# Ordering of the bank-opening matmul and of the output tiles in the TensorE stream of a four-layer conditional residual kernel

A Trainium2 kernel in raw Bass, reviewed for correctness before it was run.

## The reference

~~~python
import numpy as np
import jax
import jax.numpy as jnp
def _softmax(x, axis=-1):
    return jax.nn.softmax(x, axis=axis)
def _gelu(x):
    return jax.nn.gelu(x, approximate=True)
def _silu(x):
    return jax.nn.silu(x)
def _sigmoid(x):
    return jax.nn.sigmoid(x)
def _layernorm(x, axis=-1, eps=1e-05):
    m = jnp.mean(x, axis=axis, keepdims=True)
    v = jnp.var(x, axis=axis, keepdims=True)
    return (x - m) / jnp.sqrt(v + eps)
def _scatter_add(tgt, idx, src, axis=0):
    return tgt.at[idx].add(src)
def _segment_sum(src, seg, n):
    return jax.ops.segment_sum(src, seg, n)
kernel_name = 'mk_cond_resid_d4_seqx_r4_c98ce7'
def setup_inputs(seed: int=0):
    np.random.seed(seed)
    _w = jnp.asarray
    def _rec_inputs():
        import jax
        import jax.numpy as jnp
        _rk = jax.random.key(seed)
        x = -7.109e-05 + 0.9999 * jax.random.normal(jax.random.fold_in(_rk, 1), (32, 64, 1024), jnp.float32)
        _lenS = 64 - jax.random.randint(jax.random.fold_in(_rk, 7), (32,), 0, max(1, 64 // 4) + 1, jnp.int32)
        _lenS2 = 64 - jax.random.randint(jax.random.fold_in(_rk, 8), (32,), 0, max(1, 64 // 4) + 1, jnp.int32)
        itok_B_0_15 = jax.random.randint(jax.random.fold_in(_rk, 11), (32,), 0, 16, jnp.int32)
        itok_B_0_2 = jax.random.randint(jax.random.fold_in(_rk, 12), (32,), 0, 3, jnp.int32)
        itok_B_0_7 = jax.random.randint(jax.random.fold_in(_rk, 13), (32,), 0, 8, jnp.int32)
        return (x, itok_B_0_15, itok_B_0_2, itok_B_0_7)
    x, itok_B_0_15, itok_B_0_2, itok_B_0_7 = _rec_inputs()
    def _L0_cond_setup():
        import jax, jax.numpy as jnp
        import numpy as np
        B, C, T = (64, 64, 1024)
        S, D = (16, 64)
        key = jax.random.key(seed)
        k1, k2, k3 = jax.random.split(key, 3)
        x = jax.random.normal(k1, (B, C, T), dtype=jnp.float32)
        condition = jax.random.randint(k2, (B,), 0, S, dtype=jnp.int64)
        bound = float(np.sqrt(6.0 / C))
        weights = jax.random.uniform(k3, (S, C, D), dtype=jnp.float32, minval=-bound, maxval=bound)
        return {'x': x, 'condition': condition, 'weights': weights}
    _L0_cond_all = _L0_cond_setup()
    _L0_cond_in = {k: v for k, v in _L0_cond_all.items() if k in ('weights',)}
    del _L0_cond_all
    def _L1_cond_setup():
        import jax, jax.numpy as jnp
        import numpy as np
        SCALING = 16.0 / 16
        key = jax.random.key(seed)
        k1, k2, k3, k4, k5 = jax.random.split(key, 5)
        B, S, D_IN, D_OUT, R, N_ADPT = (8, 512, 1024, 1024, 16, 16)
        x = jax.random.normal(k1, (B, S, D_IN), dtype=jnp.float32)
        adapter_indices = jax.random.randint(k2, (B,), 0, N_ADPT, dtype=jnp.int32)
        W = jax.random.normal(k3, (D_IN, D_OUT), dtype=jnp.float32) * 0.02
        lora_A = jax.random.normal(k4, (N_ADPT, D_IN, R), dtype=jnp.float32) * 0.02
        lora_B = jax.random.normal(k5, (N_ADPT, R, D_OUT), dtype=jnp.float32) * 0.02
        return {'x': x, 'adapter_indices': adapter_indices, 'W': W, 'lora_A': lora_A, 'lora_B': lora_B}
    _L1_cond_all = _L1_cond_setup()
    _L1_cond_in = {k: v for k, v in _L1_cond_all.items() if k in ('W', 'lora_A', 'lora_B')}
    del _L1_cond_all
    def _L2_cond_setup():
        import jax, jax.numpy as jnp
        import numpy as np
        B, S, D_IN, D_OUT = (4, 512, 1024, 1024)
        R, NUM_LABELERS = (32, 5)
        LORA_SCALING = 16 / 32
        key = jax.random.key(seed)
        k1, k2, k3, k4, k5 = jax.random.split(key, 5)
        x = jax.random.normal(k1, (B, S, D_IN), dtype=jnp.float32)
        labeler_index = jax.random.randint(k2, (B,), 0, NUM_LABELERS, dtype=jnp.int64)
        W = jax.random.normal(k3, (D_OUT, D_IN), dtype=jnp.float32) * 0.02
        lora_A = jax.random.normal(k4, (NUM_LABELERS, D_IN, R), dtype=jnp.float32) * 0.02
        lora_B_w = jax.random.normal(k5, (D_OUT, R), dtype=jnp.float32) * 0.02
        return {'x': x, 'labeler_index': labeler_index, 'W': W, 'lora_A': lora_A, 'lora_B_w': lora_B_w}
    _L2_cond_all = _L2_cond_setup()
    _L2_cond_in = {k: v for k, v in _L2_cond_all.items() if k in ('W', 'lora_A', 'lora_B_w')}
    del _L2_cond_all
    def _L3_cond_setup():
        import jax, jax.numpy as jnp
        import numpy as np
        TOP_K = 2
        LANG_BIAS = 5.0
        SCALING = 32.0 / 16.0
        LANGUAGE_PAD_ID = -1
        key = jax.random.key(seed)
        ks = jax.random.split(key, 6)
        B, T, D, O, E, R = (4, 512, 1024, 1024, 8, 16)
        x = jax.random.normal(ks[0], (B, T, D), dtype=jnp.float32)
        language_ids = jax.random.randint(ks[1], (B,), 0, E).astype(jnp.int64)
        W = jax.random.normal(ks[2], (O, D), dtype=jnp.float32) * (1.0 / np.sqrt(D))
        Wr = jax.random.normal(ks[3], (E, D), dtype=jnp.float32) * (1.0 / np.sqrt(D))
        A = jax.random.normal(ks[4], (E, R, D), dtype=jnp.float32) * (1.0 / np.sqrt(D))
        Bm = jax.random.normal(ks[5], (O, R), dtype=jnp.float32) * 0.0
        Bm = jnp.broadcast_to(Bm, (E, O, R)) + jax.random.normal(ks[5], (E, O, R), dtype=jnp.float32) * 0.02
        return {'x': x, 'language_ids': language_ids, 'W': W, 'Wr': Wr, 'A': A, 'B': Bm}
    _L3_cond_all = _L3_cond_setup()
    _L3_cond_in = {k: v for k, v in _L3_cond_all.items() if k in ('W', 'Wr', 'A', 'B')}
    del _L3_cond_all
    return {'x': x, 'itok_B_0_15': itok_B_0_15, 'itok_B_0_2': itok_B_0_2, 'itok_B_0_7': itok_B_0_7, 'L0_cond_weights': _L0_cond_in['weights'], 'L1_cond_W': _L1_cond_in['W'], 'L1_cond_lora_A': _L1_cond_in['lora_A'], 'L1_cond_lora_B': _L1_cond_in['lora_B'], 'L2_cond_W': _L2_cond_in['W'], 'L2_cond_lora_A': _L2_cond_in['lora_A'], 'L2_cond_lora_B_w': _L2_cond_in['lora_B_w'], 'L3_cond_W': _L3_cond_in['W'], 'L3_cond_Wr': _L3_cond_in['Wr'], 'L3_cond_A': _L3_cond_in['A'], 'L3_cond_B': _L3_cond_in['B']}
def reference(x, itok_B_0_15, itok_B_0_2, itok_B_0_7, L0_cond_weights, L1_cond_W, L1_cond_lora_A, L1_cond_lora_B, L2_cond_W, L2_cond_lora_A, L2_cond_lora_B_w, L3_cond_W, L3_cond_Wr, L3_cond_A, L3_cond_B):
    import jax
    import jax.numpy as jnp
    def _L0_cond_ref(x, condition, weights):
        import jax, jax.numpy as jnp
        import numpy as np
        B, C, T = (64, 64, 1024)
        S, D = (16, 64)
        W = weights[condition]
        return jnp.einsum('bct,bcd->bdt', x, W)
    def _L1_cond_ref(x, adapter_indices, W, lora_A, lora_B):
        import jax, jax.numpy as jnp
        import numpy as np
        SCALING = 16.0 / 16
        base_out = jnp.einsum('bsi,io->bso', x, W)
        A = lora_A[adapter_indices]
        Bm = lora_B[adapter_indices]
        xr = jnp.einsum('bsi,bir->bsr', x, A)
        lora_out = jnp.einsum('bsr,bro->bso', xr, Bm)
        return base_out + lora_out * SCALING
    def _L2_cond_ref(x, labeler_index, W, lora_A, lora_B_w):
        import jax, jax.numpy as jnp
        import numpy as np
        B, S, D_IN, D_OUT = (4, 512, 1024, 1024)
        R, NUM_LABELERS = (32, 5)
        LORA_SCALING = 16 / 32
        base = jnp.einsum('bsi,oi->bso', x, W)
        labelers_A = lora_A[labeler_index]
        low = jnp.einsum('bsi,bir->bsr', x, labelers_A)
        delta = jnp.einsum('bsr,or->bso', low, lora_B_w) * LORA_SCALING
        return base + delta
    def _L3_cond_ref(x, language_ids, W, Wr, A, B):
        import jax, jax.numpy as jnp
        import numpy as np
        TOP_K = 2
        LANG_BIAS = 5.0
        SCALING = 32.0 / 16.0
        LANGUAGE_PAD_ID = -1
        base = jnp.einsum('btd,od->bto', x, W)
        E = Wr.shape[0]
        logits = jnp.einsum('btd,ed->bte', x.astype(jnp.float32), Wr.astype(jnp.float32))
        expert_targets = language_ids
        valid = expert_targets >= 0
        tgt = jnp.where(valid, expert_targets, 0)
        bias = jax.nn.one_hot(tgt, E, dtype=logits.dtype) * LANG_BIAS
        bias = jnp.where(valid[:, None], bias, 0.0)
        logits = logits + bias[:, None, :]
        topw, topi = jax.lax.top_k(logits, TOP_K)
        weights = jax.nn.softmax(topw, axis=-1)
        gates = jnp.sum(jax.nn.one_hot(topi, E, dtype=weights.dtype) * weights[..., None], axis=-2)
        gates = gates.astype(x.dtype)
        h = jnp.einsum('btd,erd->bter', x, A)
        lora_out = jnp.einsum('bter,bte,eor->bto', h, gates, B)
        return base + SCALING * lora_out
    x = x + _L0_cond_ref(x, itok_B_0_15, L0_cond_weights)
    x = x + _L1_cond_ref(x, itok_B_0_15, L1_cond_W, L1_cond_lora_A, L1_cond_lora_B)
    x = x + _L2_cond_ref(x, itok_B_0_2, L2_cond_W, L2_cond_lora_A, L2_cond_lora_B_w)
    x = x + _L3_cond_ref(x, itok_B_0_7, L3_cond_W, L3_cond_Wr, L3_cond_A, L3_cond_B)
    return x
_drawn_inputs = setup_inputs
def setup_inputs(seed=0):
    import zlib
    import numpy as np
    out = dict(_drawn_inputs(seed))
    spreads = {}
    factors = {'L2_cond_lora_A': 2.927, 'L2_cond_lora_B_w': 2.919}
    for name, (base, spread) in spreads.items():
        noise = np.random.default_rng([zlib.crc32(name.encode()), seed]).standard_normal(out[name].shape)
        drawn = base * np.exp(spread * noise) if base else spread * noise
        out[name] = jnp.asarray(drawn.astype(out[name].dtype))
    for name, factor in factors.items():
        out[name] = (out[name] * factor).astype(out[name].dtype)
    return out
~~~

## The kernel before

This version failed with a data race:

~~~text
RaceCondition: Single-core race (core 0)
WRITE(b1s0_161) without proper synchronization with prior op READ(w1t1_hi_112) which is PE instruction #1363, but this WRITE is only synchronized with PE instructions through #1362. The current op is SDMA packets on HWDGE queue of SP (qSPDynamicHW) engines 0,1,2,3,4,5,6,7,8,9,10,11,12,13,14,15 (#68 on engine 0).
Prior Instruction I-4231 :  PE Matmult wait:S[s_ml]>=1 out=[dt.float32@bank3_set:[[512, 128], [1, 512]]] in=[dt.float32r@b11_hi_57_set:[[2048, 128], [1, 512]], dt.float32r@w1t1_hi_112_set:[[1024, 128], [1, 128]]] start_tensor_calc=True stop_tensor_calc=True tile_size=(128, 128) tile_position=(0, 0) 
Current Instruction I-365 :  SP DMACopy out=[dt.float32@b1s0_161_set:[[1224, 48], [1, 1160]], R64[SP_bcreg0_lo:SP_bcreg0_hi]] in=[dt.float32@b1scr_set:R[SP_tmp_363][[1320, 48], [1, 1160]], R64[SP_bcreg0_lo:SP_bcreg0_hi]] queue=qSPDynamicHW mode=Copy oob_is_err=True cce_op=AluOpType.bypass single_packet=False ant_dge_precooked=True  update:S[s_b1s0]+=16
~~~

Parts that the change does not touch are left out, as marked.

~~~python
from contextlib import ExitStack
import concourse.bass as bass
from concourse import mybir
F32 = mybir.dt.float32
F32R = mybir.dt.float32r
I32 = mybir.dt.int32
U32 = mybir.dt.uint32
ALU = mybir.AluOpType
ACT = mybir.ActivationFunctionType
P = 128
BANK = 512
LANG_BIAS = 5.0
SCALE2 = 16 / 32
SCALE3 = 32.0 / 16.0
def cond_resid_kernel(nc, x, idx_adapter, idx_labeler, idx_language, w0, w1, a1, w2, a2, b2, w3, b3, out):
    B, T, D = out.shape
    _, NA, _, R1 = a1.shape
    _, NL, _, R2 = a2.shape
    E = w3.shape[2] - D - b3.shape[0]
    R3 = b3.shape[0] // E
    K = D // P
    PER = P // T
    NB = B // PER
    assert PER == 2 and K == 8 and D == 2 * BANK and E * R3 == P and NB % 2 == 0
    ER = E * R3
    C3 = ER + E
    A2C = NL * R2
    EC = C3 + A2C
    XC = D + EC
    SC = C3 + PER * (R2 + R1)
    SEG1 = 3 * R1
    SEG2 = 4 * R2
    LORA = NA * R1 // P
    ROWS = LORA + K
    F3C = 3 * P
    WIDTH_A = [F3C, F3C, D - 2 * F3C + C3]
    LABELERS = [range(3, NL), range(0), range(0, 3)]
    WIDTH = [w + R2 * len(n) for w, n in zip(WIDTH_A, LABELERS)]
    ORDER = [2, 0, 1]
    ACC_A = 3 * (K + 1)
    ACC_B = 3 * ROWS
    def f32(ap):
        return ap.bitcast(F32)
    def above(engine, semaphore, value):
        if not isinstance(value, int) or value > 0:
            engine.wait_ge(semaphore, value)
    def held(engine, value):
# ... lines 48 to 52 left out
    BASE = 16512
# ... lines 54 to 64 left out
    EY = [Y0, Y0 + 8 * K * WIDTH[0], Y0 + 8 * K * (WIDTH[0] + WIDTH[1])]
    W2S = pair("w2s", [P, K, D], X0)
    KH = K // 2
    HALF = 4 * KH * BANK
    MR = [at("mr_left", [P, K, BANK], F32, X0 + 2 * HALF), at("mr_right", [P, K, BANK], F32, X0)]
    TR = [at(f"tr{n + 1}", [P, KH, BANK], F32, X0 + (4 + n) * HALF) for n in range(4)]
    LOW = dict(b11=X0 + 2 * HALF, b21=X0 + 3 * HALF, b22=X0 + HALF, **{f"t{n + 1}": X0 + (4 + n) * HALF for n in range(4)})
    HIGH = dict(b11=EY[2], t1=EY[2] + HALF, t2=EY[0], b21=EY[0] + HALF, t3=EY[0] + 2 * HALF,
                b22=EY[1], t4=EY[1] + HALF)
    MO = {n: (at(f"{n}_hi", [P, KH, BANK], F32R, HIGH[n]), at(f"{n}_lo", [P, KH, BANK], F32R, LOW[n])) for n in HIGH}
    RAWOF = dict(b11=MR[0][:, 0:KH, :], b21=MR[0][:, KH:K, :], b22=MR[1][:, KH:K, :],
                 **{f"t{n + 1}": TR[n][:, :, :] for n in range(4)})
    b1stage = [pair(f"b1stage{n}", [P, BANK], X0 + 5 * HALF + 4096 * n) for n in range(3 * LORA)]
    EX = [pair(f"e{c}", [P, K, WIDTH[c]], EY[c]) for c in range(3)]
    G = [pair(f"g{c}", [P, K, WIDTH_A[c]], at_) for c, at_ in enumerate((EY[1], Z0, EY[0]))]
# ... lines 80 to 83 left out
    TBA = at("tba", [P, K, A2C], F32, Z0)
    TBC = at("tbc", [P, K, C3], F32, Z0 + 4 * K * A2C)
    W1T = [pair("w1t0", [P, K, P], Z0 + 27136), pair("w1t1", [P, K, P], Z0 + 18944)]
    raw = [at(f"raw{n}", [P, K, P], F32, R0 + 4096 * n) for n in range(2)]
    bdraw = [at(f"bdraw{s}", [P, P], F32, R0 + 8192 + 512 * s) for s in range(2)]
    BD = [pair(f"bd{s}", [P, P], R0 + 9216 + 1024 * s) for s in range(2)]
# ... lines 90 to 119 left out
    XN = (small("xn_hi", [P, SC], F32R), small("xn_lo", [P, SC], F32R))
    GHT = [(small(f"ght{s}_hi", [P, P], F32R), small(f"ght{s}_lo", [P, P], F32R)) for s in range(2)]
# ... lines 122 to 125 left out
    S = pair("s", [P, K, SC], EY[2] + 2 * HALF)
    CS = pair("cs", [P, KH, P], EY[0] + 3 * HALF)
    B3 = pair("b3", [P, D], EY[1] + 2 * HALF)
    b3raw = at("b3raw", [P, D], F32, EY[1] + 2 * HALF + 4 * D)
    assert EY[1] + 2 * HALF + 8 * D <= EY[2] and EY[2] + 2 * HALF + 8 * K * SC <= Z0
    B1C = D + C3 + PER * R2
    after_a2 = Z0 + 4 * K * A2C
    DS = pair("ds", [P, KH, P], after_a2 + 4 * B1C)
# ... lines 134 to 141 left out
    XA = W1T[0]
    XB = pair("xb", [P, K, P], X0)
# ... lines 144 to 149 left out
    XM = [[wide(CS[z][:, :, :]) for z in range(2)], [wide(XB[z][:, 0:KH, :]) for z in range(2)]]
    with ExitStack() as ctx:
        bank = [ctx.enter_context(nc.psum_tensor(f"bank{n}", [P, BANK], F32)) for n in range(8)]
        def sem(name):
            return ctx.enter_context(nc.semaphore(name))
        b1scr = nc.dram_tensor("b1scr", (NA, 3, R1, XC), F32).ap()
        b2scr = nc.dram_tensor("b2scr", (SEG2, D + C3), F32).ap()
# ... lines 157 to 208 left out
        s_xnh = sem("s_xnh")
        s_xnl = sem("s_xnl")
        s_wide = sem("s_wide")
        s_cp = sem("s_cp")
# ... lines 213 to 232 left out
        NP = NB // 2
        LAST = ROWS - 1 - LORA
        OPS = 6
        PRODUCTS = 7
        PRODUCT = {n: i + 1 for i, n in enumerate(("p1", "p5", "p6", "p2", "p7", "p3", "p4"))}
        SPLIT_HI = {n: i + 1 for i, n in enumerate(("b11", "t1", "t2a", "b21a", "t3a", "t2b", "b21b", "t3b", "b22", "t4"))}
        SPLIT_LO = {n: i + 1 for i, n in enumerate(("b11", "t1a", "t2a", "b21a", "t1b", "t2b", "b21b", "t3a", "t3b", "b22", "t4"))}
        FRONT, BACK, WHOLE = slice(0, KH - 1), slice(KH - 1, KH), slice(0, KH)
# ... lines 241 to 251 left out
        TILES = ((0, 0), (0, 1), (1, 1), (1, 0))
        BA, BB, BC, BD_, YB, RT = 0, 1, 2, 3, 4, 6
        Z1, Z2 = slice(SC, SC + P), slice(SC + P, SC + 2 * P)
        BETWEEN = {(0, 6): (8, 9, 10, 11), (0, 7): (12, 13, 14, 15), (1, 4): (16, 17, 18, 19), (1, 5): (20, 21, 22, 23)}
        WARM = 18
        OUTER = 6
        COLUMN = [0, F3C, 2 * F3C]
# ... lines 259 to 263 left out
        IDENTITIES = [("g", n) if kind else ("w", n) for n in range(K) for kind in ((0, 1) if n >= 2 * F3C // P else (0,))] \
            + [("g", K + k) for k in range(3)] + [("g", 2 * K + 3 + k) for k in range(3)]
        DIAG = {it: n + 1 for n, it in enumerate(IDENTITIES)}
# ... lines 267 to 271 left out
        def _(sp):
# ... lines 273 to 277 left out
            def load_chunk(m):
                c = ORDER[m]
                for h in range(2):
                    if m == 2 and h == 0:
                        sp.wait_ge(s_g3l, 2 * K)
                    ks = slice(4 * h, 4 * h + 4)
# ... lines 284 to 292 left out
            def load_rows(r, u, src):
                if isinstance(r, int) and r < 2:
                    sp.wait_ge(s_g3l, 3 * K)
                else:
# ... lines 297 to 320 left out
            sp.wait_ge(s_idx, 48)
            def index(tile, n, count):
                return sp.value_load(tile[0:1, bass.ds(n, 1)], min_val=0, max_val=count - 1)
            def load_w0(b, s):
                for h in range(PER):
# ... lines 326 to 351 left out
            load_b1s(1, 1)
            def pair_io(p, last):
                if not last:
                    for s in range(2):
                        sp.wait_ge(s_idx, 48)
# ... lines 357 to 362 left out
                for n, (s, c) in enumerate(TILES):
# ... lines 364 to 368 left out
                    sp.dma_start(orows[bass.ds(2 * p + s, 1)].rearrange("a t d -> (a t) d")[:, c * BANK:(c + 1) * BANK], ost[n][:, :]
                                 ).then_inc(s_st[n], 16)
                    if n % 2 and not last:
                        done = held(sp, 4 * p + n + 1)
                        sp.wait_ge(s_idx, 48)
# ... lines 374 to 376 left out
            with sp.Fori(1, NP - 1) as p:
                pair_io(p, False)
            pair_io(NP - 1, True)
            for n in range(4):
                sp.wait_ge(s_st[n], 16 * NP)
        @block.gpsimd
        def _(pool):
# ... lines 384 to 481 left out
            right_of(3, KH - 1)
            def pair_sums(p, last):
                r11, r12, r21 = raw[0][:, 0:KH, :], raw[0][:, KH:K, :], raw[1][:, 0:KH, :]
                pool.wait_ge(s_raw[0], 16 * p + 16 * (ROWS // 2 + 1))
                pool.wait_ge(s_opl, OPS * p + 2)
                nc.gpsimd.tensor_tensor(tmp[:, :, :], tmp[:, :, :], r11, ALU.subtract).then_inc(s_sum, 1)
                if isinstance(p, int) and p == 0:
                    select(1)
                pool.wait_ge(s_opl, OPS * p + 3)
                nc.gpsimd.tensor_tensor(tmp[:, :, :], r12, tmp[:, :, :], ALU.subtract).then_inc(s_sum, 1)
                pool.wait_ge(s_opl, OPS * p + 4)
                nc.gpsimd.tensor_tensor(r21, r11, r21, ALU.subtract).then_inc(s_sum, 1)
                if not last:
                    select(2 * p + 2)
                    first_sum(p + 1)
# ... lines 497 to 500 left out
            with pool.Fori(1, NP - 1) as p:
                pair_sums(p, False)
            pair_sums(NP - 1, True)
        @block.scalar
        def _(act):
# ... lines 506 to 514 left out
            def w1_hi(r, u):
                if not (isinstance(r, int) and r == 0):
                    act.wait_ge(s_acc, ACC_A + 3 * (r - 1))
                if isinstance(r, int) and r < LORA:
                    act.wait_ge(s_raw[u], 16)
                else:
                    act.wait_ge(s_diag1, r - LORA + 1)
                nc.scalar.activation(W1T[u][0][:, :, :], raw[u][:, :, :], ACT.Copy).then_inc(s_w1h, 1)
            act.wait_ge(s_tab, 1)
            nc.scalar.activation(ex[:, :], ex[:, :], ACT.Exp).then_inc(s_tab, 1)
# ... lines 525 to 536 left out
            for m, c in enumerate(ORDER):
                w = WIDTH_A[c]
                for ob in range(K + 1):
                    for g in BETWEEN.get((m, ob), ()):
                        g_hi(g)
                    if m == 2 and ob in (1, 2):
                        part = A2PART[ob - 1]
                        ls, at_ = LABELERS[part], WIDTH_A[part]
                        act.wait_ge(s_a2, 16)
                        nc.scalar.activation(EX[part][0][:, :, at_:].rearrange("p k (l r) -> p l k r", r=R2),
                                             a2raw[:, ls[0]:ls[-1] + 1], ACT.Copy).then_inc(s_a2h, 1)
                    if m == 2 and ob == K - 1:
                        act.wait_ge(s_a2l, 2)
                        w1_hi(0, 0)
                    if ob == K and m > 0:
                        act.wait_ge(s_b2st, 16 * m)
                    act.wait_ge(s_acc, n + 1)
# ... lines 554 to 583 left out
            def split_hi(name, ks):
                nc.scalar.activation(MO[name][0][:, ks, :], RAWOF[name][:, ks, :], ACT.Copy).then_inc(s_mh, 1)
            def operand_hi(dst, src):
                nc.scalar.activation(dst, src, ACT.Copy).then_inc(s_oph, 1)
            def left_hi(p):
                act.wait_ge(s_raw[0], 16 * p + 16 * (ROWS // 2 + 1))
                above(act, s_add, 3 * p)
                operand_hi(XA[0][:, :, :], raw[0][:, :, :])
            def xn_hi(b, to):
                act.wait_ge(s_nar, b + 1)
# ... lines 594 to 607 left out
            def xm_hi(slot, src):
                nc.scalar.activation(XM[slot][0], src[:, :], ACT.Copy).then_inc(s_xmh, 1)
            def pair_hi(p, last):
                b0, b1 = 2 * p, 2 * p + 1
                first = isinstance(p, int) and p == 0
                made = PRODUCTS * p
                act.wait_ge(s_sum, 4 * p + 1)
                if not first:
                    act.wait_ge(s_mix, 4 * p - 1)
                operand_hi(CS[0][:, :, :], tmp[:, :, :])
                if first:
                    act.wait_ge(s_tr, formed(2, KH - 1))
                    split_hi("t2", BACK)
                    split_hi("b21", BACK)
                act.wait_ge(s_sum, 4 * p + 2)
                if not first:
                    act.wait_ge(s_st[0], 16 * p)
                    act.wait_ge(s_st[1], 16 * p)
# ... lines 626 to 629 left out
                act.wait_ge(s_raw[1], 16 * p + 16 * (ROWS // 2 + 1))
                if first:
                    act.wait_ge(s_tr, formed(3, KH - 1))
                else:
# ... lines 634 to 636 left out
                operand_hi(XB[0][:, :, :], raw[1][:, :, :])
                if first:
                    split_hi("t3", BACK)
                h2_t(b0, 0)
# ... lines 641 to 643 left out
                operand_hi(CS[0][:, :, :], raw[1][:, 0:KH, :])
                if first:
                    split_hi("b22", WHOLE)
                exp_of(b0)
                xn_hi(b1, YB)
                act.wait_ge(s_sum, 4 * p + 3)
                operand_hi(XB[0][:, 0:KH, :], tmp[:, :, :])
                if first:
                    split_hi("t4", WHOLE)
                ght_hi(b0, 0)
                if first:
                    act.wait_ge(s_b3, 16)
                    nc.scalar.activation(B3[0][:, :], b3raw[:, :], ACT.Copy).then_inc(s_b3h, 1)
# ... lines 657 to 659 left out
                h2_t(b1, 1)
                if not last:
                    left_hi(p + 1)
                act.wait_ge(s_wide, made + PRODUCT["p3"])
                xm_hi(1, bank[BD_])
                exp_of(b1)
                if not last:
                    xn_hi(b0 + 2, YB + 1)
                ght_hi(b1, 1)
# ... lines 669 to 680 left out
            act.wait_ge(s_rd, 3 * KH)
            split_hi("b11", WHOLE)
            act.wait_ge(s_tr, formed(1, KH - 1))
            split_hi("t1", WHOLE)
# ... lines 685 to 698 left out
            with act.Fori(1, NP - 1) as p:
                pair_hi(p, False)
            pair_hi(NP - 1, True)
        @block.vector
        def _(dve):
            V = nc.vector
# ... lines 705 to 710 left out
            def w1_lo(r, u):
                dve.wait_ge(s_w1h, r + 1)
                lo(W1T[u][1][:, :, :], raw[u][:, :, :], W1T[u][0][:, :, :], s_w1l)
            V.memset(ex[:, :], 0.0).then_inc(s_tab, 1)
            for n, (k, lo_, hi_) in enumerate(W2PIECES):
# ... lines 716 to 723 left out
            for m, c in enumerate(ORDER):
                w = WIDTH_A[c]
                for ob in range(K + 1):
                    for g in BETWEEN.get((m, ob), ()):
                        g_lo(g)
                    if m == 2 and ob in (1, 2):
                        part = A2PART[ob - 1]
                        ls, at_ = LABELERS[part], WIDTH_A[part]
                        dve.wait_ge(s_a2h, ob)
                        lo(EX[part][1][:, :, at_:].rearrange("p k (l r) -> p l k r", r=R2), a2raw[:, ls[0]:ls[-1] + 1],
                           EX[part][0][:, :, at_:].rearrange("p k (l r) -> p l k r", r=R2), s_a2l)
                    if m == 2 and ob == K - 1:
                        w1_lo(0, 0)
                    dve.wait_ge(s_acch, n + 1)
# ... lines 738 to 787 left out
            def split_lo(name, ks, hi_count):
                dve.wait_ge(s_mh, hi_count)
                lo(MO[name][1][:, ks, :], RAWOF[name][:, ks, :], MO[name][0][:, ks, :], s_ml)
            def operand_lo(dst, src, hi, count):
                dve.wait_ge(s_oph, count)
                lo(dst, src, hi, s_opl)
            def left_lo(p):
                operand_lo(XA[1][:, :, :], raw[0][:, :, :], XA[0][:, :, :], OPS * p + 1)
            def xn_lo(b, to):
                dve.wait_ge(s_xnh, b + 1)
                lo(XN[1][:, :], bank[to][:, 0:SC], XN[0][:, :], s_xnl)
            def xm_lo(slot, src, count):
                dve.wait_ge(s_xmh, count)
# ... lines 801 to 804 left out
            STEPS = 13
            NARROW_STEPS = 2
# ... lines 807 to 850 left out
            def gates(b, s, steps):
                nar = bank[RT + s]
                dve.wait_ge(s_ex, b + 1)
                steps.then(V.tensor_scalar(den[:, :], ex[:, :], 1.0, 1.0 / SCALE3, ALU.add, ALU.mult))
                steps.hold()
                steps.then(V.reciprocal(gw[:, 0:1], den[:, :]))
                steps.hold()
                steps.then(V.tensor_tensor(gw[:, 1:2], gw[:, 0:1], ex[:, :], ALU.mult))
                steps.hold()
                for m in range(2):
                    steps.then(V.tensor_scalar(gm[:, m, :], iota[:, :], topf[:, m:m + 1], gw[:, m:m + 1], ALU.is_equal, ALU.mult))
                steps.hold()
                steps.then(V.tensor_tensor(gate[:, :], gm[:, 0, :], gm[:, 1, :], ALU.add))
                steps.hold()
                V.tensor_tensor(gh[:, :, :], nar[:, 0:ER].rearrange("p (e r) -> p e r", e=E),
                                gate[:, :].unsqueeze(2).to_broadcast([P, E, R3]), ALU.mult).then_inc(s_gh, 1)
            def pair_lo(p, last):
                b0, b1 = 2 * p, 2 * p + 1
                first = isinstance(p, int) and p == 0
                made, ops = PRODUCTS * p, OPS * p
                steps = Steps(p, 2 * STEPS * p)
                operand_lo(CS[1][:, :, :], tmp[:, :, :], CS[0][:, :, :], ops + 2)
                if first:
                    dve.wait_ge(s_tr, formed(4, KH - 1))
                    split_lo("t2", BACK, SPLIT_HI["t2b"])
                first_low_rank(b0, 0, steps)
                operand_lo(DS[1][:, :, :], tmp[:, :, :], DS[0][:, :, :], ops + 3)
                if first:
                    split_lo("b21", BACK, SPLIT_HI["b21b"])
                second_low_rank(b0, 0, steps)
                operand_lo(XB[1][:, :, :], raw[1][:, :, :], XB[0][:, :, :], ops + 4)
                if first:
                    dve.wait_ge(s_tr, formed(3, KH - 1))
                    split_lo("t3", FRONT, SPLIT_HI["t3a"])
                route(b0, 0, steps)
                operand_lo(CS[1][:, :, :], raw[1][:, 0:KH, :], CS[0][:, :, :], ops + 5)
                dve.wait_ge(s_wide, made + PRODUCT["p6"])
                dve.wait_ge(s_cp, 2 * p + 1)
                V.tensor_tensor(bank[BB][:, :], bank[BB][:, :], held_p1[:, :], ALU.add).then_inc(s_add, 1)
                if first:
                    split_lo("t3", BACK, SPLIT_HI["t3b"])
                dve.wait_ge(s_add, 3 * p + 1)
                dve.wait_ge(s_cp, 2 * p + 2)
                V.tensor_tensor(bank[BD_][:, :], bank[BB][:, :], held_p5[:, :], ALU.add).then_inc(s_add, 1)
                gates(b0, 0, steps)
                if first:
                    split_lo("b22", WHOLE, SPLIT_HI["b22"])
                xn_lo(b1, YB)
                operand_lo(XB[1][:, 0:KH, :], tmp[:, :, :], XB[0][:, 0:KH, :], ops + 6)
                first_low_rank(b1, 1, steps)
                ght_lo(b0, 0)
                if first:
                    split_lo("t4", WHOLE, SPLIT_HI["t4"])
                second_low_rank(b1, 1, steps)
                dve.wait_ge(s_wide, made + PRODUCT["p7"])
                V.tensor_tensor(bank[BC][:, :], bank[BB][:, :], held_p5[:, :], ALU.add).then_inc(s_add, 1)
                xm_lo(0, bank[BA], 4 * p + 1)
                if first:
                    dve.wait_ge(s_b3h, 1)
                    lo(B3[1][:, :], b3raw[:, :], B3[0][:, :], s_b3l)
                route(b1, 1, steps)
                if not last:
                    left_lo(p + 1)
                xm_lo(1, bank[BD_], 4 * p + 2)
                gates(b1, 1, steps)
                if not last:
                    xn_lo(b0 + 2, YB + 1)
                ght_lo(b1, 1)
                xm_lo(0, bank[BC], 4 * p + 3)
                xm_lo(1, bank[BB], 4 * p + 4)
                for n in (1, 3):
                    dve.wait_ge(s_y, 4 * p + n + 1)
                    V.tensor_copy(ost[n][:, :], bank[YB + 1][:, :]).then_inc(s_yd, 1)
            rows_raw(ROWS - 1, 1)
            dve.wait_ge(s_tr, formed(1, KH - 1))
            split_lo("b11", WHOLE, SPLIT_HI["b11"])
            dve.wait_ge(s_tr, formed(2, KH - 2))
            split_lo("t1", FRONT, SPLIT_HI["t1"])
            dve.wait_ge(s_s0h, 1)
            lo(S[1][:, :, 0:C3], TBC[:, :, :], S[0][:, :, 0:C3], s_s0l)
            left_lo(0)
            dve.wait_ge(s_tr, formed(4, KH - 2))
            split_lo("t2", FRONT, SPLIT_HI["t2a"])
            split_lo("b21", FRONT, SPLIT_HI["b21a"])
            dve.wait_ge(s_b2st, 16 * 3)
            V.memset(f32(h1c[:, :]), 0.0).then_inc(s_z, 1)
            dve.wait_ge(s_tr, formed(2, KH - 1))
            split_lo("t1", BACK, SPLIT_HI["t1"])
            xn_lo(0, YB)
            dve.wait_ge(s_z, 1)
            dve.wait_ge(s_cst, E + 4)
            pair_lo(0, False)
            with dve.Fori(1, NP - 1) as p:
                pair_lo(p, False)
            pair_lo(NP - 1, True)
        @block.tensor
        def _(pe):
            TERMS = ((0, 0), (0, 1), (1, 0))
            def product(to, ob, c, ks):
                w = WIDTH_A[c]
                for k in ks:
                    if ob < K:
                        terms = [(W2S[a][:, k, ob * P:(ob + 1) * P], z) for a, z in TERMS]
                    else:
                        terms = [(B2X[z][:, k, :], z) for z in range(2)]
                    for n, (lhs, z) in enumerate(terms):
                        ins = nc.tensor.matmul(to[:, 0:w], lhs, G[c][z][:, k, 0:w], start=(k == 0 and n == 0),
                                               stop=(k == K - 1 and n == len(terms) - 1), skip_group_check=True)
                return ins
            pe.wait_ge(s_id, 2)
            for _ in range(WARM):
                nc.tensor.transpose(bank[7][:, 0:P], ident[:, :], ident[:, :])
            for k in range(K):
                pe.wait_ge(s_g3l, k + 1)
                pe.wait_ge(s_w2l, k + 2 if k else 1)
                for ob in range(OUTER):
                    if k == 0 and ob == K // 2:
                        pe.wait_ge(s_w2l, 2)
                    ins = product(bank[ob], ob, ORDER[0], [k])
                    if k == K - 1:
                        ins.then_inc(s_acc, 1)
            n = OUTER
            for m, c in enumerate(ORDER):
                for ob in range(OUTER if m == 0 else 0, K + 1):
                    if m > 0 and ob == 0:
                        pe.wait_ge(s_g3l, K * (m + 1))
                    if m == 0 and ob == K:
                        pe.wait_ge(s_b2l, 2)
                    pe.wait_ge(s_accl, n - 5)
                    product(bank[n % 6], ob, c, range(K)).then_inc(s_acc, 1)
                    n += 1
            def rows(r, u):
                for j, c in enumerate(ORDER):
                    if j == 0:
                        pe.wait_ge(s_w1l, r + 1)
                    if isinstance(r, int) and r == 0:
                        pe.wait_ge(s_accl, ACC_A - 2 + j)
                    elif isinstance(r, int) and LORA <= r < 2 + LORA:
                        pe.wait_ge(s_accl, ACC_A + 3 * (r - 2) + j + 1)
                    elif not isinstance(r, int):
                        if j == 0:
                            pe.wait_ge(s_rd, 3 * r + (3 - 3 * (2 + LORA)))
                        else:
                            pe.wait_ge(s_ra, 4 * r + (2 * j - 4 * (2 + LORA)))
                    for k in range(K):
                        for a, z in TERMS:
                            ins = nc.tensor.matmul(stage_bank(u, j)[:, 0:WIDTH[c]], W1T[u][a][:, k, :], EX[c][z][:, k, :],
                                                   start=(k == 0 and (a, z) == TERMS[0]), stop=(k == K - 1 and (a, z) == TERMS[-1]))
                    ins.then_inc(s_acc, 1)
            pe.wait_ge(s_a2l, 2)
            for r in range(2 + LORA):
                rows(r, r % 2)
            with pe.Fori(1 + LORA // 2, ROWS // 2) as i:
                rows(2 * i, 0)
                rows(2 * i + 1, 1)
            def narrow(b, left, to):
                pe.wait_ge(s_sel, 4 * b + 4)
                above(pe, s_xnl, b)
                for k in range(K):
                    for a, z in TERMS:
                        ins = nc.tensor.matmul(bank[to][:, 0:SC], left[a][:, k, :], S[z][:, k, :], start=(k == 0 and (a, z) == TERMS[0]),
                                               stop=(k == K - 1 and (a, z) == TERMS[-1]), skip_group_check=True)
                ins.then_inc(s_nar, 1)
            LEFT = dict(p1=(XA, 0), p5=(CS, 0), p6=(DS, 0), p2=(XA, KH), p7=(CS, 0), p3=(XB, 0), p4=(XB, KH))
            RIGHT = dict(p1="b11", p5="t1", p6="t2", p2="b21", p7="t3", p3="b22", p4="t4")
            TO = dict(p1=BA, p5=BC, p6=BB, p2=BA, p7=BB, p3=BD_, p4=BB)
            OPENS = ("p1", "p5", "p6")
            def part(name, lo_, hi_):
                (left, k0), right, to = LEFT[name], MO[RIGHT[name]], bank[TO[name]]
                for n in range(lo_, hi_):
                    k, (a, z) = n // 3, TERMS[n % 3]
                    ins = nc.tensor.matmul(to[:, :], left[a][:, k0 + k, :], right[z][:, k, :], start=(name in OPENS and n == 0),
                                           stop=(n == 3 * KH - 1), skip_group_check=True)
                if hi_ == 3 * KH:
                    ins.then_inc(s_wide, 1)
            def mixed(b, s):
                pe.wait_ge(s_bd, b + 1)
                pe.wait_ge(s_xnl, b + 1)
                for a, z in TERMS:
                    ins = nc.tensor.matmul(bank[RT + s][:, 0:SC], BD[s][a][:, :], XN[z][:, :], start=(a, z) == TERMS[0],
                                           stop=(a, z) == TERMS[-1], skip_group_check=True)
                ins.then_inc(s_small, 1)
            def h1_across(b, s):
                pe.wait_ge(s_h1c, 2 * b + 2)
                nc.tensor.matmul(bank[RT + s][0:2 * SEG1, Z1], f32(h1c[:, :]), ident[:, :], is_transpose=True, start=False, stop=True,
                                 skip_group_check=True).then_inc(s_th, 1)
            def h1_into(b, s, p):
                pe.wait_ge(s_hts, 2 * b + 1)
                pe.wait_ge(s_b1s[s], 64 * p + 64)
                nc.tensor.matmul(bank[RT + s][:, 0:C3 + PER * R2], h1T[s][:, :], b1s[s][:, D:], start=False, stop=True,
                                 skip_group_check=True).then_inc(s_small, 1)
            def h2_across(b, s):
                pe.wait_ge(s_h2c, 2 * b + 2)
                nc.tensor.matmul(bank[RT + s][0:SEG2, Z2], f32(h2c[:, :, :]).rearrange("p m r -> p (m r)"), ident[:, :], is_transpose=True,
                                 start=False, stop=True, skip_group_check=True).then_inc(s_th, 1)
            def h2_into(b, s):
                pe.wait_ge(s_hts, 2 * b + 2)
                nc.tensor.matmul(bank[RT + s][:, 0:C3], h2T[s][:, :], b2s[:, D:D + C3], start=False, stop=True,
                                 skip_group_check=True).then_inc(s_small, 1)
            def gated_across(b, s):
                pe.wait_ge(s_gh, b + 1)
                nc.tensor.transpose(bank[RT + s][:, Z1], gh[:, :, :].rearrange("p e r -> p (e r)"), ident[:, :]).then_inc(s_tg, 1)
            def tile(p, n, first):
                s, c = TILES[n]
                to, cols = bank[YB + n % 2], slice(c * BANK, (c + 1) * BANK)
                above(pe, s_yd if n % 2 else s_ya, 2 * p + n // 2)
                pe.wait_ge(s_xml, 4 * p + n + 1)
                for a, z in TERMS:
                    ins = nc.tensor.matmul(to[:, :], BD[s][a][:, :], XM[n % 2][z], start=(a, z) == TERMS[0], stop=False, skip_group_check=True)
                ins.then_inc(s_mix, 1)
                nc.tensor.matmul(to[:, :], h1T[s][:, :], b1s[s][:, cols], start=False, stop=False, skip_group_check=True)
                nc.tensor.matmul(to[:, :], h2T[s][:, :], b2s[:, cols], start=False, stop=False, skip_group_check=True)
                pe.wait_ge(s_ghl, 2 * p + s + 1)
                if first and n == 0:
                    pe.wait_ge(s_b3l, 1)
                for a, z in TERMS:
                    ins = nc.tensor.matmul(to[:, :], GHT[s][a][:, :], B3[z][:, cols], start=False, stop=(a, z) == TERMS[-1], skip_group_check=True)
                ins.then_inc(s_y, 1)
            def pair_products(p, last):
                b0, b1 = 2 * p, 2 * p + 1
                first = isinstance(p, int) and p == 0
                def there(split):
                    if first:
                        pe.wait_ge(s_ml, SPLIT_LO[split])
                there("b11")
                part("p1", 0, 5)
                mixed(b0, 0)
                part("p1", 5, 11)
                h1_across(b0, 0)
                part("p1", 11, 12)
                pe.wait_ge(s_opl, OPS * p + 2)
                there("t1b")
                part("p5", 0, 3)
                h1_into(b0, 0, p)
                part("p5", 3, 11)
                h2_across(b0, 0)
                part("p5", 11, 12)
                pe.wait_ge(s_opl, OPS * p + 3)
                there("t2b")
                part("p6", 0, 4)
                if first:
                    pe.wait_ge(s_b2s, 16)
                h2_into(b0, 0)
                part("p6", 4, 12)
                pe.wait_ge(s_opl, OPS * p + 4)
                narrow(b1, XB, YB)
                pe.wait_ge(s_cp, 2 * p + 1)
                there("b21b")
                part("p2", 0, 6)
                mixed(b1, 1)
                part("p2", 6, 12)
                gated_across(b0, 0)
                pe.wait_ge(s_add, 3 * p + 2)
                pe.wait_ge(s_opl, OPS * p + 5)
                there("t3b")
                part("p7", 0, 1)
                h1_across(b1, 1)
                part("p7", 1, 6)
                h1_into(b1, 1, p)
                part("p7", 6, 12)
                pe.wait_ge(s_opl, OPS * p + 6)
                there("b22")
                part("p3", 0, 2)
                h2_across(b1, 1)
                part("p3", 2, 8)
                h2_into(b1, 1)
                part("p3", 8, 12)
                pe.wait_ge(s_add, 3 * p + 3)
                there("t4")
                part("p4", 0, 12)
                if not last:
                    pe.wait_ge(s_opl, OPS * p + 7)
                    narrow(b0 + 2, XA, YB + 1)
                gated_across(b1, 1)
                for n in range(4):
                    tile(p, n, first)
            pe.wait_ge(s_rd, 3 * LAST + 3)
            pe.wait_ge(s_ra, 4 * LAST + 2)
            pe.wait_ge(s_ml, SPLIT_LO["b11"])
            nc.tensor.matmul(bank[BD_][:, :], W1T[1][0][:, 0, :], MO["b11"][0][:, 0, :], start=True, stop=True, skip_group_check=True)
            pe.wait_ge(s_s0l, 1)
            pe.wait_ge(s_opl, 1)
            narrow(0, XA, YB)
            pair_products(0, False)
            with pe.Fori(1, NP - 1) as p:
                pair_products(p, False)
            pair_products(NP - 1, True)
_OUTS = [((32, 64, 1024), "float32")]
def lay_out(x, itok_B_0_15, itok_B_0_2, itok_B_0_7, L0_cond_weights, L1_cond_W, L1_cond_lora_A, L1_cond_lora_B,
            L2_cond_W, L2_cond_lora_A, L2_cond_lora_B_w, L3_cond_W, L3_cond_Wr, L3_cond_A, L3_cond_B):
    import numpy as _np
    def blocks(a):
        return a.reshape(-1, P, a.shape[1] // P, P).transpose(0, 3, 2, 1)
    def front(a):
        return a.reshape(a.shape[0], -1, P, a.shape[2]).transpose(2, 0, 1, 3)
    D = x.shape[2]
    third = _np.concatenate([L3_cond_W, L3_cond_A.reshape(-1, D), L3_cond_Wr])
    return [
        ("x", blocks(x.reshape(-1, D))),
        ("adapter", itok_B_0_15), ("labeler", itok_B_0_2), ("language", itok_B_0_7),
        ("w0", L0_cond_weights),
        ("b1w1", blocks(_np.concatenate([L1_cond_lora_B.reshape(-1, D), L1_cond_W]))),
        ("a1", front(L1_cond_lora_A)),
        ("w2", L2_cond_W),
        ("a2", front(L2_cond_lora_A)),
        ("b2", L2_cond_lora_B_w.reshape(-1, P, L2_cond_lora_B_w.shape[1]).transpose(1, 0, 2)),
        ("w3a3wr", third.T.reshape(-1, P, third.shape[0])),
        ("b3", L3_cond_B.transpose(0, 2, 1).reshape(-1, D)),
    ]
def kernel(**inputs):
    import numpy as _np
    import concourse.bacc as _bacc
    from concourse import mybir as _mybir
    from concourse.bass_utils import run_bass_kernel_spmd as _run
    nc = _bacc.Bacc("TRN2", target_bir_lowering=False, num_devices=1)
    arrays, args = {}, []
    for name, a in lay_out(**{n: _np.asarray(v) for n, v in inputs.items()}):
        a = _np.ascontiguousarray(a)
        arrays[f"in_{name}_dram"] = a
        args.append(nc.dram_tensor(f"in_{name}_dram", a.shape, _mybir.dt.from_np(a.dtype), kind="ExternalInput").ap())
    for i, (shape, dtype) in enumerate(_OUTS):
        dt = _mybir.dt.from_np(_np.dtype(dtype))
        args.append(nc.dram_tensor(f"out_{i}_dram", shape, dt, kind="ExternalOutput").ap())
    cond_resid_kernel(nc, *args)
    r = _run(nc, [arrays], core_ids=[0])
    return r.results[0]["out_0_dram"]
~~~

## The change

The seven-product block scheme lets VectorE place a sum in `bank[BD_]` and then has `p3` accumulate onto it, so one throw-away matmul must first set the written-bits over all 512 columns. The change feeds that matmul from `XA`, and issues it once the first left operand is ready. It also makes the second output tile wait until the next pair's narrow result has been read out of the bank the two share. Everything else in the TensorE stream keeps its order.

~~~diff
--- before.py
+++ after.py
@@ -1049,12 +1049,14 @@
                                  skip_group_check=True).then_inc(s_small, 1)
             def gated_across(b, s):
                 pe.wait_ge(s_gh, b + 1)
                 nc.tensor.transpose(bank[RT + s][:, Z1], gh[:, :, :].rearrange("p e r -> p (e r)"), ident[:, :]).then_inc(s_tg, 1)
-            def tile(p, n, first):
+            def tile(p, n, first, last):
                 s, c = TILES[n]
                 to, cols = bank[YB + n % 2], slice(c * BANK, (c + 1) * BANK)
                 above(pe, s_yd if n % 2 else s_ya, 2 * p + n // 2)
+                if n == 1 and not last:
+                    pe.wait_ge(s_xnl, 2 * p + 3)
                 pe.wait_ge(s_xml, 4 * p + n + 1)
                 for a, z in TERMS:
                     ins = nc.tensor.matmul(to[:, :], BD[s][a][:, :], XM[n % 2][z], start=(a, z) == TERMS[0], stop=False, skip_group_check=True)
                 ins.then_inc(s_mix, 1)
@@ -1122,15 +1124,15 @@
                     pe.wait_ge(s_opl, OPS * p + 7)
                     narrow(b0 + 2, XA, YB + 1)
                 gated_across(b1, 1)
                 for n in range(4):
-                    tile(p, n, first)
+                    tile(p, n, first, last)
             pe.wait_ge(s_rd, 3 * LAST + 3)
             pe.wait_ge(s_ra, 4 * LAST + 2)
             pe.wait_ge(s_ml, SPLIT_LO["b11"])
-            nc.tensor.matmul(bank[BD_][:, :], W1T[1][0][:, 0, :], MO["b11"][0][:, 0, :], start=True, stop=True, skip_group_check=True)
             pe.wait_ge(s_s0l, 1)
             pe.wait_ge(s_opl, 1)
+            nc.tensor.matmul(bank[BD_][:, :], XA[0][:, 0, :], MO["b11"][0][:, 0, :], start=True, stop=True, skip_group_check=True)
             narrow(0, XA, YB)
             pair_products(0, False)
             with pe.Fori(1, NP - 1) as p:
                 pair_products(p, False)
~~~

## The check

The check is the build for the chip, then a run in the instruction-level simulator with its race detector on. The run must end, and the outputs must be finite and agree with the reference within bounds. The ways it can end:

A. it passes
B. a data race: two accesses to the same memory (SBUF, PSUM or DRAM) that nothing orders, a PSUM bank conflict among them
C. a semaphore race: a wait that different increments can meet, or an increment or clear that is not ordered with a wait and can change what the wait sees
D. deadlock or hang: instructions wait on each other for ever, whether the build finds the cycle, the simulator stops, or the run times out
E. NaN or inf turns up in an output or on the way
F. wrong values: finite, but they differ from the reference by more than the check allows
G. a read of memory that was never written or still holds another tile's data, or an access out of bounds
H. the build refuses the kernel: no space, an operand or instruction that the hardware rules do not allow, or a check of the builder such as low-precision accumulation
I. the chip stops the program with an error

## The review, before the run

**Reported race.** The opening matmul read `W1T[1][0]`, whose bytes `b1s0` reuses. The SP load was ordered only behind the PE instruction before it. The stationary operand is now `XA[0][:, 0, :]`, with `XA = W1T[0]`, which must stay intact for `narrow` and the products anyway. After `rows`, no visible PE instruction reads `W1T[1]`.

**New reads of `XA[0]`.**
- The write before: `left_hi(0)` on ACT, then `left_lo(0)`, whose increment is `s_opl` 1. The matmul now stands behind `pe.wait_ge(s_opl, 1)`, so the hi half is ordered transitively.
- The next visible write: `left_hi(1)` waits for `s_add` 3. That increment follows `s_wide` at `p7`, which is later in PE order than this matmul.
- `MO["b11"][0]` is behind `s_ml` 1 and is never rewritten.

**`bank[BD_]` (bank 3).**
- The last row's evacuation of this bank is covered by `s_rd` 24, unchanged.
- VectorE first writes the bank after `s_wide` reaches `p6`, so after this matmul.
- The matmul covers 512 columns with `start=True`. The PSUM page of the Trainium skill says that only TensorE changes the written-bits, so they stay set for `p3`, which has no start. No later start touches bank 3.

**Bank YB+1 (bank 5).**
- `narrow(b0 + 2, XA, YB + 1)` fills it. ACT `xn_hi` and then DVE `xn_lo` read it.
- On DVE, `xm_lo(1, bank[BD_], 4p+2)` comes before that `xn_lo`. The old wait `s_xml` 4p+2 therefore let tile 1 overwrite a bank still being read.
- `s_xnl` gains 1 in the prologue and 2 per non-last pair. `xn_lo(b1)` gives 2p+2 and `xn_lo(b0+2)` gives 2p+3, exactly the new wait: 3 for p=0, 5 for p=1, 31 for p=14.
- In the last pair, p=15, the total ends at 32 and a wait for 33 would hang. `not last` excludes it.
- Only DVE increments `s_xnl`, in order, so no other increment can meet the wait.

**Deadlock through the new wait.**
- `xn_lo(b0+2)` needs `gates(b1,1)` and ACT's `xn_hi`, which needs `s_nar` 2p+3.
- The PE issues that `narrow` before `gated_across(b1, 1)` and before every tile.
- ACT reaches `xn_hi` after `exp_of(b1)`, ahead of the tile evacuations. Nothing visible on this path needs tile 1's `s_mix` or `s_y`.

**Other banks across pairs.**
- YB: `mixed(b1)` waits for `s_xnl` 2p+2 before tile 0. The next `narrow` into YB follows `s_opl` 6(p+1)+4, after ACT's evacuations of pair p.
- BA, BB and BC: tiles 0, 3 and 2 wait for `s_xml` 4p+1, 4p+4 and 4p+3 before the next pair's products.
- RT+s: `s_ghl` 2p+1 and 2p+2 precede the next `mixed`.
- Tile 3 waits for `s_yd` 2p+1, so it follows the copy of tile 1.

**SBUF reuse.**
- `CS` waits for `s_mix` 4p-1, which is tile 2 of the previous pair. The half-overwrite of `XB` follows `s_nar` for b1.
- `tmp` and `raw[1]` are guarded by `s_opl` +2, +3 and +4. The six operand counts per pair match `OPS = 6`.
- The low-half splits overwrite raw blocks in place, each behind the matching `formed` wait. `SPLIT_LO` agrees with the DVE order.

**Build and numerics.** Both operands are float32r, with 128 stationary and 512 moving columns. `last` is a parameter of `pair_products`, and `tile` receives it. The discarded product is finite and is overwritten, so no values change.

**Least trusted.** The steady state beyond the old stopping point was never exercised in this version, and several guards are in omitted lines: `held` for `b1s`, the store wait for `ost[3]`, the reuse of `XB` in later pairs, and the placement of `held_p1` and `held_p5`. A second aliasing race of the reported kind could be there. The visible ordering is consistent throughout.

Chances: A 0.66, B 0.19, C 0.03, D 0.03, E 0.01, F 0.04, G 0.02, H 0.01, I 0.01.

Forecast: A.

## The result

The version passed the check. It also gave the right result on a Trainium2 chip.

## Why

**The reported race.** The tool message sets an SP write of `b1s0` against a PE read of `w1t1_hi`. The write was ordered only through PE instruction #1362, and the read was #1363. The printed reader has bank 3 as output, `b11_hi` as moving operand and a wait on `s_ml`. It is the opening matmul, one place behind what the load was ordered with. The change does not strengthen the load's wait. It removes the late reader: the stationary operand is now `XA[0][:, 0, :]`, and `XA = W1T[0]`.

**The new operand has its own writer.** ACT writes `XA[0]` in `left_hi(0)`. DVE's `left_lo(0)` waits for that write and raises `s_opl` to 1. The matmul now stands below `pe.wait_ge(s_opl, 1)`. Exchanging the operand while leaving the matmul where it was would have left PE reading `XA[0]` with nothing visible ordering it behind `left_hi(0)` (not run).

In the printed lines, the next write of `XA[0]` is `left_hi(1)`. It waits through `above(act, s_add, 3 * p)` for 3. That third increment follows `p7` on PE, which comes after the opening matmul.

The move adds no wait. PE already had to pass `s_s0l` and `s_opl` before `narrow(0, XA, YB)`, and the opening matmul raises no semaphore.

**Why the opening matmul must stay.** `p3` is not in `OPENS`, so it has no start and must add to the sum that VectorE wrote into `bank[BD_]`. `product` earlier opened banks 0 to 5 with a width of at most 392 columns, and `rows`, whose banks are picked in omitted lines, opened its banks with at most 488. By the PSUM page of the Trainium skill, such a start clears the bits of the whole bank and sets them only in the written columns, and VectorE writes change none. Without a 512-column matmul, columns still clear would be overwritten by `p3`, giving wrong sums (not run).

**Bank 5, `bank[YB + 1]`.** In a pair that is not the last, PE writes it in `narrow(b0 + 2, XA, YB + 1)`. ACT and DVE read it in `xn_hi` and `xn_lo`, and tile 1 then opens it again.

Tile 1's older waits do not reach that read. `s_xml` 4p+2 comes from `xm_lo(1, bank[BD_], 4 * p + 2)`, which precedes `xn_lo(b0 + 2, YB + 1)` on DVE. `s_yd` 2p belongs to earlier pairs. `s_ghl` 2p+1 comes from `ght_lo(b0, 0)`, also earlier. The new `pe.wait_ge(s_xnl, 2 * p + 3)` closes the gap, for ACT's read as well, because `xn_lo` waits for `s_xnh`.

**The count.** `NB` is 32 // 2 = 16 and `NP` is 8. `s_xnl` gets 1 in the prologue, 2 in each of pairs 0 to 6, and 1 in pair 7. It ends at 16. The new wait asks for 3 in pair 0 and 15 in pair 6. Pair 7 would ask for 17, which never comes, so dropping `not last` would hang (not run).

**No cycle.** In code order PE issues `narrow(b0 + 2, ...)`, then `gated_across(b1, 1)`, then tile 0, then tile 1. The holder of the wait, `xn_lo(b0 + 2)`, needs that `narrow`, ACT's `xn_hi`, and DVE steps fed by earlier PE work. In the printed code none of these needs tile 1. The run ended, which agrees.

**Not settled.** No run has the operand change without the tile wait, so whether the detector would have reported bank 5 next is open. The addresses of `b1s` and the waits that order its loads are in omitted lines. That they are sufficient rests on the passing run.

## On a chip

The stated chip run gave the right result, but it does not show that every timing of the engines has been met. By the PSUM page of the Trainium skill, written-bits persist from one kernel to the next, and two engines in one bank and quadrant at once raise an error and mostly bring wrong or lost data. The matmuls with a start guard against the first and the waits against the second; one good run does neither.

## The review in hindsight

The forecast was right. Two steps decided it. The first followed `XA[0]` to the printed writes on both sides: `left_hi(0)` behind `s_opl` 1, and `left_hi(1)` behind `s_add` 3. The second showed that `s_xml` 4p+2 precedes `xn_lo(b0+2)` on DVE and that 2p+3 is the exact count reached there.

There is a real flaw, in the trip counts. The review writes "31 for p=14" and "In the last pair, p=15, the total ends at 32 and a wait for 33 would hang". That takes 16 pairs. The code has `PER = P // T` = 2, `NB = B // PER` = 16 and `NP = NB // 2` = 8. The last pair is p=7, the total is 16, the largest wait is 15 in p=6, and the unmet one would be 17. The formula and the `not last` conclusion stand, since both scale with the loop.

The review also says the bits stay set for `p3`, but not why the earlier, narrower starts in that bank make the opening matmul necessary.

## What to carry to other kernels

When a race is cured by giving an instruction another operand, treat the new operand as a new access: find the write before it, the write after it, and the semaphore that orders each. When one PSUM bank serves two purposes in a loop, check that the later writer waits, directly or through a chain of waits, for every reader to finish, and not merely for an earlier step of the same engine. Derive the trip count from the shapes before putting numbers on the waits, and compare the last trip's demand with the final total. Where a run stops at the first race reported, the work after that point has not been exercised, so check the later trips by reading.
